# A change to a kernel

A Trainium2 kernel in raw Bass. Each change is traced through the code before it is run; then its result is given, and at the end why.

## The kernel

This version passes the check below. Parts that the changes do not touch are left out, as marked.

~~~python
import concourse.bass as bass
from concourse import mybir
from contextlib import ExitStack
PHASES = 8
B, S, D = 4, 512, 128
KC = 77
P = 128
NT = B * S // P
TB = 4
NB = NT // TB
EPS = 1e-5
NE = 8
H, HD = 16, 8
# ... lines 14 to 20 left out
NEG = -1e30
LH, LD = 8, 128
KEYS = S + KC
KP = KC + 1
XS = 4
# ... lines 26 to 28 left out
def build(nc, x_in, ctx_t, ctx_rows, mask0, mask1, mask2, attn_w, cols, rows, gates,
# ... lines 30 to 34 left out
    AX = mybir.AxisListType
    ds = bass.ds
    stack = ExitStack()
    with stack:
        def sb(name, shape, dt=f32):
            return stack.enter_context(nc.sbuf_tensor(name, shape, dt))
        def sem(name):
            return stack.enter_context(nc.semaphore(name))
        psum = stack.enter_context(nc.psum_tensor("psum", [P, 8 * 512], f32))
        def bank(n, width=512):
            return psum[:, n * 512:n * 512 + width]
        x = sb("x", [P, NT, D])
        xh = sb("xh", [P, NT * P], f32r)
        xl = sb("xl", [P, NT * P], f32r)
        xn = sb("xn", [P, NT, D])
        ident = sb("ident", [P, P])
        identb = sb("identb", [P, P], bf16)
        ones_row = sb("ones_row", [1, P])
        stats = sb("stats", [P, NT, 6])
        mv = sb("mv", [P, NT, 2])
# ... lines 55 to 57 left out
        rstd = sb("rstd", [P, NT])
        rtmp = sb("rtmp", [P, NT])
        rstd2 = sb("rstd2", [P, NT])
# ... lines 61 to 64 left out
        pcols = sb("pcols", [P, 8])
# ... lines 66 to 80 left out
        maskneg = sb("maskneg", [P, 3, NT, KC], bf16)
        seen = sb("seen", [P, B])
        smax = sb("smax", [P, 2, HG])
        shared = sb("shared", [P, 3 * NT * P])
        m0u = shared[:, 0:NT * KC // 4].bitcast(u8).rearrange("p (t k) -> p t k", k=KC)
        m1i = shared[:, 512:512 + B * KC].bitcast(i32).rearrange("p (b k) -> p b k", k=KC)
        m1f = shared[:, 1024:1024 + B * KC].rearrange("p (b k) -> p b k", k=KC)
        m2u = shared[:, 1536:1536 + TB * KC // 4].bitcast(u8).rearrange("p (t k) -> p t k", k=KC)
# ... lines 89 to 93 left out
        rden = sb("rden", [P, H])
        onorm = [sb(f"onorm{s}", [P, H, HD]) for s in range(2)]
        wraw = sb("wraw", [P, 3072])
        kf = wraw[:, 2560:2560 + B * KC]
# ... lines 98 to 104 left out
        hl = [hhl[:, (4 + s) * 512:(5 + s) * 512] for s in range(4)]
        yacc = xn[:, :, :].rearrange("p t d -> p (t d)")
# ... lines 107 to 128 stand in the diff
        xp5 = [[kb[:, 4096:4608], tails[0]], [tails[1], tails[2]]]
        kxh = [wh[:, 1024 + s * 640:1024 + s * 640 + S + KP] for s in range(2)]
# ... lines 131 to 135 left out
        xprob = [shared[:, s * 640:s * 640 + KEYS] for s in range(XS)]
        xdiag = [shared[:, XS * 640 + s * P:XS * 640 + (s + 1) * P] for s in range(XS)]
        xg = [shared[:, XS * 768 + s * 512:XS * 768 + (s + 1) * 512] for s in range(2)]
# ... lines 139 to 148 stand in the diff
        xn_ready, xT_ps, xh_done, xl_done = sem("xn_ready"), sem("xT_ps"), sem("xh_done"), sem("xl_done")
        x_done = sem("x_done")
# ... lines 151 to 153 left out
        mask_done = sem("mask_done")
        q_ps, q_evac, qh_done, q_ready = sem("q_ps"), sem("q_evac"), sem("qh_done"), sem("q_ready")
        vx_ps, vx_ready, kb_ready = sem("vx_ps"), sem("vx_ready"), sem("kb_ready")
        s_ready, s_used, p_ready = sem("s_ready"), sem("s_used"), sem("p_ready")
# ... lines 158 to 166 stand in the diff
        xw_in = [sem(f"xw_in{s}") for s in range(2)]
        pj_ps, pj_hi, pj_lo = sem("pj_ps"), sem("pj_hi"), sem("pj_lo")
        xs_ready, xs_max, x_exp, x_rec, x_norm = (
            sem("xs_ready"), sem("xs_max"), sem("x_exp"), sem("x_rec"), sem("x_norm"))
# ... lines 171 to 176 stand in the diff
        class Steps:
            def __init__(self, eng, s):
                self.eng, self.sem, self.base, self.n = eng, s, 0, 0
            def link(self, ins):
                self.n += 1
                ins.then_inc(self.sem, 1)
                self.eng.wait_ge(self.sem, self.base + self.n)
# ... lines 184 to 189 left out
        def experts(name, index, route, w_dram, count, unroll, chunks, gated, func):
# ... lines 191 to 198 left out
            f.cb_in = [sem(f"{name}_cb_in{s}") for s in range(unroll)] if route is not None else None
# ... lines 200 to 212 left out
        def weights_free(f):
            return 7 if f.index == 7 else f.index - 1
        def y_banks(f):
            return 2 if f.gated else 4
        def h_bank(f, k):
            return bank(H_BANKS[k % 4] if f.gated else k % 4)
        phases = []
        phases.append(("attn", 0))
        phases.append(("ffn", experts("f0", 1, 0, f0, NE, 2, 2, False, ACT.Gelu)))
        phases.append(("attn", 1))
        phases.append(("ffn", experts("f1", 3, None, f1, NE, 2, 4, True, ACT.Silu)))
        phases.append(("attn", 2))
        phases.append(("ffn", experts("f2", 5, 1, f2, NE + 1, 3, 4, False, ACT.Silu)))
# ... lines 226 to 250 stand in the diff
                    with sp.Fori(0, LH // 2) as i:
                        for s in range(2):
                            sp.wait_ge(x_split, i * 2 + (s + 1))
                            sp.dma_start(wraw[:, s * 512:(s + 1) * 512],
                                         xw[ds(i * 2 + s, 1), :, :].rearrange("e p n -> p (e n)")
                                         ).then_inc(xw_in[s], 16)
                if kind != "ffn":
# ... lines 258 to 267 stand in the diff
                    for s in range(f.U):
                        sp.wait_ge(f.split, i * f.U + (s + 1))
# ... lines 270 to 275 stand in the diff
                                     comb_dram[f.route][ds(i * f.U + s, 1), :].broadcast_to([P, NT * P])).then_inc(f.cb_in[s], 16)
            sp.wait_ge(x_done, len(phases))
            sp.dma_start(out.rearrange("b (t p) d -> p (b t) d", p=P), x[:]).then_inc(out_stored, 16)
            sp.wait_ge(out_stored, 16)
        @block.gpsimd
        def _(pool):
            st = Steps(pool, pool_step)
# ... lines 283 to 288 stand in the diff
            g.memset(cmask[:], 1.0)
            g.memset(spreadp[:], 0.0)
            g.memset(prows[:, 2, :], 0.0)
            st.link(g.memset(tri[:], 1.0))
            for m in (ident, identb):
# ... lines 294 to 307 left out
            st.link(g.affine_select(out=tri[:], in_=tri[:], compare_op=ALU.is_ge, fill=0.0, base=-1,
                                    pattern=[[1, NE], [-1, NE]], channel_multiplier=0))
            for s in range(2):
# ... lines 311 to 317 stand in the diff
                    with pool.Fori(0, 2) as i:
                        for s in range(2):
                            it = i + 2 * l
                            pool.wait_ge(s_ready, it * 32 + (CREDIT + 16 * (s + 1) - 32))
                            for src, dst in ((kh, kbh), (kl, kbl)):
                                ins = g.tensor_tensor(
                                    out=dst[s].rearrange("p (h k) -> p h k", h=H),
                                    in0=bcast(src[:, l, ds(i * 2 * KC + s * KC, KC)].bitcast(f32), H, 1),
                                    in1=bcast(hmask[:], KC, 2), op=ALU.mult)
                            ins.then_inc(kb_ready, 1)
# ... lines 328 to 333 stand in the diff
                            pool.wait_ge(xw_in[s], i * 16 + 16)
                            pool.wait_ge(xy_ready, i * 8 + 4 * (s + 1))
                            pool.sem_inc(pool_turn, 1)
                            g.tensor_scalar(raw[:, 0:P], raw[:, 0:P], LD ** -0.5, 1.0, ALU.mult, ALU.mult
                                            ).then_inc(x_scaled, 1)
                            pool.wait_ge(x_scaled, i * 2 + (s + 1))
                            pool.sem_inc(pool_turn, 1)
                            g.tensor_scalar(wh[:, w], raw, 1.0, 1.0, ALU.mult, ALU.mult).then_inc(x_split_hi, 1)
                            pool.wait_ge(x_split_hi, i * 2 + (s + 1))
                            g.tensor_tensor(out=wl[:, w], in0=raw, in1=wh[:, w].bitcast(f32),
                                            op=ALU.subtract).then_inc(x_split, 1)
                        split(0)
                        split(1)
                else:
                    for s in range(f.U):
# ... lines 349 to 354 stand in the diff
                            pool.wait_ge(f.w_in[s], i * 16 + 16)
                            pool.wait_ge(f.h_used, i * f.NK + (s + 1) * NB * f.nf)
                            pool.sem_inc(pool_turn, 1)
                            g.tensor_scalar(wh[:, sl], wraw[:, sl], 1.0, 1.0, ALU.mult, ALU.mult).then_inc(f.wsplit_hi, 1)
                            pool.wait_ge(f.wsplit_hi, i * f.U + (s + 1))
                            g.tensor_tensor(out=wl[:, sl], in0=wraw[:, sl], in1=wh[:, sl].bitcast(f32),
                                            op=ALU.subtract).then_inc(f.split, 1)
        @block.scalar
        def _(act):
            a = nc.scalar
            for l in range(3):
                act.wait_ge(k_free, l + 1)
                a.activation(kh[:, l, :], kf, ACT.Copy).then_inc(kh_done, 1)
            act.wait_ge(ctx_loaded, 32)
# ... lines 369 to 377 stand in the diff
                        act.wait_ge(xg_ready, b + 1)
                    else:
                        act.wait_ge(xT_ps, NB * n + b + 1)
                    a.activation(xh[:, b * 512:(b + 1) * 512], xg[b % 2] if kind == "wide" else bank(b), ACT.Copy
                                 ).then_inc(xh_done, 1)
                if kind == "wide":
                    with act.Fori(0, LH // 2) as i:
# ... lines 385 to 420 left out
                        act.sem_inc(act_turn, 1)
                        a.activation(xcur[:], xc[:, 0:3 * LH].rearrange("p (c h) -> p c h", h=LH)[:, :, ds(i * 2, 2)],
                                     ACT.Copy).then_inc(xcur_ready, 1)
# ... lines 424 to 438 left out
                if kind == "attn":
                    l, lo = f, (0 if f == 0 else 1)
                    with act.Fori(0, 2) as i:
                        it, io = i + 2 * l, i + 2 * lo
                        def prep(s):
                            act.wait_ge(q_evac, it * 2 + (s + 1))
                            a.activation(qh[s][:], qf, ACT.Copy).then_inc(qh_done, 1)
# ... lines 446 to 451 left out
                        def copy_oT(t):
                            act.wait_ge(ont_ready, io * 8 + (t + 1))
                            a.activation(oT, bank(6)[:, 0:P], ACT.Copy).then_inc(ot_done, 1)
# ... lines 455 to 468 left out
                if kind == "ffn":
                    if f.route is not None:
                        act.wait_ge(lsub_ready, f.route + 1)
                        a.activation(lexp[:], lsub[:], ACT.Exp).then_inc(lexp_ready, 1)
                        for b in range(NB):
# ... lines 474 to 479 stand in the diff
                        def func(k):
                            act.wait_ge(f.g_ready, i * f.NK + (k + 1))
                            if f.gated:
# ... lines 483 to 487 left out
                        def high(k):
                            if f.gated:
# ... lines 490 to 493 left out
                            a.activation(hh[k % 4], h_bank(f, k), ACT.Copy).then_inc(f.hh_done, 1)
# ... lines 495 to 498 left out
                                high(k - 1)
        @block.vector
# ... lines 501 to 519 stand in the diff
                if l:
                    dve.wait_ge(kl_done, l)
                if c is None:
                    ins = v.tensor_scalar(kf, bank(0, B * KC), HD ** -0.5, None, ALU.mult)
                else:
                    ins = v.tensor_scalar(kf, bank(0, B * KC), pcols[:, c + 1:c + 2], HD ** -0.5,
                                          ALU.add, ALU.mult)
                ins.then_inc(k_free, 1)
                dve.wait_ge(v_ps, l + 1)
                v.tensor_tensor(vall[:, l, :].rearrange("k (b d) -> k b d", b=B),
                                bank(1)[0:KC, :].rearrange("k (b d) -> k b d", b=B),
                                bcast(prows[0:KC, l, :], B, 1), ALU.add).then_inc(v_done, 1)
                dve.wait_ge(kh_done, l + 1)
                v.tensor_tensor(kl[:, l, :], kf, kh[:, l, :].bitcast(f32), ALU.subtract).then_inc(kl_done, 1)
            dve.wait_ge(wq_hi, 1)
            for l, c in enumerate((0, 4, 7)):
# ... lines 536 to 549 stand in the diff
                    st.link(v.tensor_tensor(vpe[rows, :], vpe[rows, :], scale, ALU.mult))
                    var = vpe[rows, :]
                st.link(v.tensor_scalar(vpe[rows, :], var, EPS, None, ALU.add))
                v.tensor_scalar(nhv[rows, :], vpe[rows, :], -0.5, None, ALU.mult)
                st.link(v.tensor_scalar(seed[rows, :], vpe[rows, :].bitcast(i32), 1, None, ALU.arith_shift_right))
                st.link(v.tensor_scalar(dst.bitcast(i32), seed[rows, :], -1.0, 1597463007.0, ALU.mult, ALU.add))
                for _ in range(3):
                    st.link(v.tensor_tensor(rtmp[rows, :], dst, dst, ALU.mult))
                    st.link(v.tensor_tensor(rtmp[rows, :], rtmp[rows, :], nhv[rows, :], ALU.mult))
                    st.link(v.scalar_tensor_tensor(dst, rtmp[rows, :], 1.5, dst, ALU.add, ALU.mult))
            def block_stats(b, added):
                dve.wait_ge(x_added, added)
                for t in range(TB):
                    v.bn_stats(stats[:, b * TB + t, :], x[:, b * TB + t, :]).then_inc(stats_done, 1)
            def back_to_x(nth, banks):
                for b in range(NB):
                    dve.wait_ge(yT_ps, NB * nth + b + 1)
                    xb = x[:, b * TB:(b + 1) * TB, :]
                    v.tensor_tensor(xb, xb, bank(banks[b]).rearrange("p (t d) -> p t d", d=D), ALU.add
                                    ).then_inc(x_added, 1)
                    if b:
# ... lines 571 to 599 stand in the diff
                    for t in range(NT):
                        ins = v.bn_stats(stats[:, t, :], x[:, t, :])
                    st.link(ins)
                else:
                    dve.wait_ge(stats_done, NT * n)
                for t in range(NT):
                    ins = v.bn_aggr(mv[:, t, :], stats[:, t, :])
                st.link(ins)
                rsqrt(rstd[:], mv[:, :, 1])
                if kind == "wide":
                    rsqrt(rstd2[:], mv[:, :, 1], rstd[:])
                    st.link(v.tensor_tensor(rstd[:], rstd[:], rstd2[:], ALU.mult))
# ... lines 612 to 616 left out
                def x_low(b):
                    if kind == "wide":
                        dve.wait_ge(xT_ps, NB * n + b + 1)
                        if b >= 2:
                            dve.wait_ge(xl_done, NB * n + b - 1)
                        v.tensor_scalar(xg[b % 2], bank(b), xc[:, 3 * LH + 3:3 * LH + 4],
                                        xc[:, 3 * LH + 4:3 * LH + 5], ALU.mult, ALU.add).then_inc(xg_ready, 1)
                    dve.wait_ge(xh_done, NB * n + b + 1)
                    v.tensor_tensor(xl[:, b * 512:(b + 1) * 512], xg[b % 2] if kind == "wide" else bank(b),
                                    xh[:, b * 512:(b + 1) * 512].bitcast(f32), ALU.subtract).then_inc(xl_done, 1)
# ... lines 627 to 632 left out
                if kind == "attn":
                    l, lo = f, (0 if f == 0 else 1)
                    if l == 0:
                        dve.sem_inc(s_used, CREDIT)
# ... lines 637 to 639 left out
                    with dve.Fori(0, 2) as i:
                        st.enter(i, per)
                        it, io = i + 2 * l, i + 2 * lo
                        def prep(s):
# ... lines 644 to 652 left out
                            v.tensor_tensor(ql[s][:], qf, qh[s][:].bitcast(f32), ALU.subtract).then_inc(q_ready, 1)
                            dve.wait_ge(vx_ps, it * 2 + (s + 1))
                            v.tensor_tensor(
# ... lines 656 to 658 left out
                                ALU.mult).then_inc(vx_ready, 1)
                        def shift(n):
# ... lines 661 to 663 left out
                            v.tensor_tensor(shifted[(n // 4) % 2][:, n % 4, :].rearrange("p (h k) -> p h k", h=HG),
                                            s3, bcast(smax[:, n % 2, :], KC, 2), ALU.subtract).then_inc(s_used, 1)
                        def norm(t):
# ... lines 667 to 675 left out
                            if l == 1:
                                dve.wait_ge(o_used, it * 8 + (t + 1))
                                xt = x[:, ds(i * 8 + t, 1), :]
                                v.tensor_tensor(xt, xt, onorm[t % 2][:].rearrange("p h d -> p (h d)").unsqueeze(1),
                                                ALU.add).then_inc(x_upd, 1)
# ... lines 681 to 684 left out
                        def update(t):
                            dve.wait_ge(out_ready, io * 8 + (t + 1))
                            xt = x[:, ds(i * 8 + t, 1), :]
                            v.tensor_tensor(xt, xt, bank(6)[:, P:2 * P].unsqueeze(1), ALU.add).then_inc(x_upd, 1)
# ... lines 689 to 705 left out
                        tile_stats(7)
# ... lines 707 to 714 stand in the diff
                            dve.wait_ge(pj_hi, w * 4 + (part + 1))
                            add, sub = ALU.add, ALU.subtract
                            if part == 0:
                                ins = v.scalar_tensor_tensor(ql[s][:], bank(0), xc[:, ds(i * 2 + u // NB, 1)],
                                                             qh[s][:].bitcast(f32), add, sub)
                            elif part == 1:
                                ins = v.scalar_tensor_tensor(kxl[s][:, 0:S], bank(0),
                                                             xc[:, ds(i * 2 + (u // NB + LH), 1)],
                                                             kxh[s][:, 0:S].bitcast(f32), add, sub)
                            elif part == 2:
                                v.scalar_tensor_tensor(kxl[s][:, S:S + KP], bank(0, KP),
                                                       xc[:, ds(i * 2 + (u // NB + LH), 1)],
# ... lines 727 to 737 left out
                        def inverse(m):
# ... lines 739 to 742 left out
                            v.reciprocal(xrd[:, z], xsum[:, z]).then_inc(x_rec, 1)
                            dve.wait_ge(x_rec, i * 32 + (m + 1))
                            v.tensor_scalar(xdiag[m % XS], ident[:], xrd[:, z], None, ALU.mult).then_inc(x_norm, 1)
# ... lines 746 to 755 left out
                        def attended_low(u):
                            dve.wait_ge(xo_hi, i * 8 + (u + 1))
                            v.scalar_tensor_tensor(oxl, bank(1), xc[:, ds(i * 2 + (u // NB + 2 * LH), 1)],
                                                   oxh.bitcast(f32), ALU.add, ALU.subtract).then_inc(xo_lo, 1)
                        def add_out(u):
# ... lines 761 to 764 left out
                            v.tensor_tensor(yb, yb, bank(1), ALU.add).then_inc(xy_used, 1)
                        for part in range(4):
                            part_low(0, part)
                        for u in range(8 + 2):
                            for qt in range(4):
# ... lines 770 to 779 left out
                                    attended_low(u - 1)
# ... lines 781 to 799 stand in the diff
                        st.link(v.tensor_tensor(tied[:], other, mine, ALU.is_equal))
                        st.link(v.tensor_tensor(tied[:], tied[:], bcast(tri[:], NT, 1), ALU.mult))
                        st.link(v.tensor_tensor(above[:], other, mine, ALU.is_gt))
                        st.link(v.tensor_tensor(above[:], above[:], tied[:], ALU.add))
                        st.link(v.tensor_reduce(rank[:], above[:], AX.X, ALU.add))
                        st.link(v.tensor_scalar(rank[:], rank[:], 2.0, None, ALU.is_lt))
                        dve.wait_ge(lexp_ready, f.route + 1)
                        st.link(v.tensor_tensor(comb[:], lexp[:], rank[:], ALU.mult))
# ... lines 808 to 820 stand in the diff
                            if f.gated:
                                dve.wait_ge(f.g_used, i * f.NK + (k + 3))
                                dve.wait_ge(f.u_ready, i * f.NK + (k + 1))
                                v.tensor_tensor(h_bank(f, k), act_out[k % 2][:], h_bank(f, k), ALU.mult
                                                ).then_inc(f.hf_done, 1)
                        def finish_low(k):
                            dve.wait_ge(f.hh_done, i * f.NK + (k + 1))
                            ins = v.tensor_tensor(hl[k % 4], h_bank(f, k), hh[k % 4].bitcast(f32), ALU.subtract)
                            ins.then_inc(f.h_ready, 1)
                        def result(s):
# ... lines 831 to 840 left out
                            v.tensor_tensor(yacc[:, sl], yacc[:, sl], y, ALU.add).then_inc(f.y_used, 1)
# ... lines 842 to 850 left out
                        while done < f.NS:
                            result(done)
# ... lines 853 to 859 stand in the diff
            def mm3(dst, lh, ll, rh, rl, start=True, stop=True):
                mm(dst, ll, rh, start=start, stop=False)
                mm(dst, lh, rl, start=False, stop=False)
                return mm(dst, lh, rh, start=False, stop=stop)
            pe.wait_ge(ctx_loaded, 32)
            for l, (ck, cv) in enumerate(((1, 2), (5, 6), (8, 9))):
                if l:
                    pe.wait_ge(k_free, l)
                mm(bank(0, B * KC), aw[:, ck * P:(ck + 1) * P], ctxT[:], start=True, stop=True).then_inc(k_ps, 1)
                if l:
                    pe.wait_ge(v_done, l)
                for b in range(B):
                    ins = mm(bank(1)[0:KC, b * D:(b + 1) * D], ctxT[:, b * KC:(b + 1) * KC],
                             aw[:, cv * P:(cv + 1) * P], start=True, stop=True)
                ins.then_inc(v_ps, 1)
# ... lines 875 to 885 stand in the diff
                    if banks[b] in banks[:b]:
                        pe.wait_ge(x_added, NB * nth + b - 1)
                    for t in range(TB):
                        ins = nc.tensor.transpose(bank(banks[b])[:, t * P:(t + 1) * P],
                                                  yacc[:, (b * TB + t) * P:(b * TB + t + 1) * P], ident[:])
                    ins.then_inc(yT_ps, 1)
            for n, (kind, f) in enumerate(phases):
                for b in range(NB):
                    pe.wait_ge(xn_ready, NB * n + b + 1)
                    for t in range(TB):
                        ins = nc.tensor.transpose(bank(b)[:, t * P:(t + 1) * P], xn[:, b * TB + t, :], ident[:])
                    ins.then_inc(xT_ps, 1)
                if kind == "attn":
                    l, lo = f, (0 if f == 0 else 1)
                    if l == 0:
                        pe.sem_inc(s_ready, CREDIT)
                        pe.wait_ge(wq_lo, 1)
                        pe.wait_ge(mask_done, 1)
                    pe.wait_ge(xl_done, NB * (n + 1))
                    with pe.Fori(0, 2) as i:
                        it, io = i + 2 * l, i + 2 * lo
                        def prep(s):
# ... lines 908 to 911 left out
                            mm3(bank(7), wqh[:, w], wql[:, w], xh[:, cur], xl[:, cur]).then_inc(q_ps, 1)
# ... lines 913 to 954 left out
                        def turn(t):
# ... lines 956 to 958 left out
                            nc.tensor.transpose(bank(6)[:, 0:P], onorm[t % 2][:].rearrange("p h d -> p (h d)"),
                                                ident[:]).then_inc(ont_ready, 1)
# ... lines 961 to 985 left out
                elif kind == "wide":
                    pe.wait_ge(xl_done, NB * (n + 1))
                    pe.sem_inc(xy_ready, 8)
                    with pe.Fori(0, LH // 2) as i:
# ... lines 990 to 992 left out
                        def project(u, part):
                            s, b, w = u % 2, u % NB, i * 8 + u
                            tk = slice(b * S, (b + 1) * S)
# ... lines 996 to 1048 left out
                        def out_product(u):
                            pe.wait_ge(xo_lo, i * 8 + (u + 1))
                            mm3(bank(1), *wt(u, 3), oxh, oxl).then_inc(xy_ready, 1)
                        for part in range(4):
                            project(0, part)
                        for u in range(8 + 2):
                            for qt in range(4):
# ... lines 1056 to 1064 left out
                                if u < 7:
                                    project(u + 1, qt)
# ... lines 1067 to 1084 stand in the diff
                        pe.wait_ge(comb_ready, r + 1)
                        for b in range(NB):
                            for t in range(TB):
                                ins = nc.tensor.transpose(bank(4 + b)[0:NE, t * P:(t + 1) * P],
# ... lines 1089 to 1094 stand in the diff
                            s, c = k // f.nf, k % f.nf
                            e, b = s // NB, s % NB
                            if b == 0 and c == 0:
                                pe.wait_ge(f.split, i * f.U + (f.U + e + 1))
                            tk = slice(b * 512, (b + 1) * 512)
                            w = slice(e * f.wc + c * P, e * f.wc + (c + 1) * P)
                            if f.gated:
# ... lines 1102 to 1104 left out
                            mm3(bank(k % 2 if f.gated else k % 4), wh[:, w], wl[:, w], xh[:, tk], xl[:, tk]).then_inc(f.g_ready, 1)
                            if f.gated:
                                w = slice(w.start + f.nf * P, w.stop + f.nf * P)
                                pe.wait_ge(f.h_ready, i * f.NK + (k + 1))
                                mm3(bank(H_BANKS[k % 4]), wh[:, w], wl[:, w], xh[:, tk], xl[:, tk]).then_inc(f.u_ready, 1)
                        def down(k):
                            s, c = k // f.nf, k % f.nf
                            e = s // NB
                            o = e * f.wc + (2 if f.gated else 1) * f.nf * P + c * P
# ... lines 1114 to 1117 left out
                            mm(dst, wl[:, o:o + P], hh[k % 4], start=(c == 0), stop=False)
                            mm(dst, wh[:, o:o + P], hl[k % 4], start=False, stop=False)
                            ins = mm(dst, wh[:, o:o + P], hh[k % 4], start=False, stop=(c == f.nf - 1))
                            ins.then_inc(f.h_used, 1)
                        for k in range(f.NK + LAG):
                            if k < f.NK:
# ... lines 1124 to 1130 stand in the diff
    import numpy as _np
    import concourse.bacc as _bacc
# ... lines 1133 to 1179 left out
~~~

## The check

Each version is built for the chip and then run in the instruction-level simulator with its race detector on. The run must end, and the outputs must be finite and agree with the reference within bounds. A version can fail by a data race, a semaphore race, a deadlock, NaN or inf, wrong values, a read of memory that it has not written, or a refusal by the build. The simulator fills memory that was never written with NaN and refuses most reads of bytes that still belong to an earlier tile.

## Change 1, to the kernel above

~~~diff
--- before.py
+++ after.py
@@ -107,22 +107,23 @@
         combs = [shared[:, s * NT * P:(s + 1) * NT * P] for s in range(3)]
         gw = sb("gw", [P, 3, NE])
         gwg = sb("gwg", [P, NE])
-        gh = sb("gh", [P, 3, NE], f32r)
-        gl = sb("gl", [P, 3, NE], f32r)
+        ghl = sb("ghl", [P, 3, 2 * NE], f32r)
+        gh, gl = ghl[:, :, 0:NE], ghl[:, :, NE:2 * NE]
         betaB = sb("betaB", [P, P])
         gbias = sb("gbias", [P, NE])
         logits = sb("logits", [P, NT, NE])
         lmax = sb("lmax", [P, NT])
         lsub = sb("lsub", [P, NT, NE])
         lexp = sb("lexp", [P, NT, NE])
-        tri = sb("tri", [P, NE, NE])
-        above = xn[:, 0:TB * 2, :].rearrange("p t d -> p (t d)").rearrange("p (t a b) -> p t a b", a=NE, b=NE)
-        tied = xn[:, TB * 2:, :].rearrange("p t d -> p (t d)").rearrange("p (t a b) -> p t a b", a=NE, b=NE)
+        tri = sb("tri", [P, NE, NE], bf16)
+        above = shared[:, 2048:2048 + NT * NE * NE // 2].bitcast(bf16).rearrange("p (t a b) -> p t a b", a=NE, b=NE)
+        tied = shared[:, 3072:3072 + NT * NE * NE // 2].bitcast(bf16).rearrange("p (t a b) -> p t a b", a=NE, b=NE)
         rank = sb("rank", [P, NT, NE])
         xc = sb("xc", [P, 3 * LH + 5])
         xcur = sb("xcur", [P, 3, 2])
         crow = wraw[0:KC, 2048:2048 + B * D].rearrange("k (b d) -> k b d", b=B)
         media = sb("media", [P, 2, B * KP], f32r)
+        med_full = shared[:, 2 * NT * P:2 * NT * P + B * KC]
         mh, ml = media[:, 0, :], media[:, 1, :]
         tails = [wl[:, 1024 + n * 512:1024 + (n + 1) * 512] for n in range(4)]
         xp4 = [[kb[:, 0:2048], kb[:, 2048:4096]], [hhl[:, 0:2048], hhl[:, 2048:4096]]]
@@ -139,10 +140,11 @@
         oxh, oxl = [k[:, :, :].rearrange("p l k -> p (l k)")[:, 0:S] for k in (kh, kl)]
         wsum = sb("wsum", [P, NT])
         comb = sb("comb", [P, NT, NE])
-        combT = xn[0:NE, :, :].rearrange("e t d -> e (t d)")
+        combT = shared[0:NE, 0:NT * P]
         one_rows = sb("one_rows", [NT, P])
         comb_dram = [nc.dram_tensor(f"comb_dram{n}", [NE + 1, NT * P], f32, kind="Internal").ap() for n in range(3)]
         x_loaded, ctx_loaded, small_loaded = sem("x_loaded"), sem("ctx_loaded"), sem("small_loaded")
+        mask_loaded, late_loaded = sem("mask_loaded"), sem("late_loaded")
         out_stored = sem("out_stored")
         consts = sem("consts")
         dve_step, act_step, pool_step = sem("dve_step"), sem("act_step"), sem("pool_step")
@@ -158,9 +160,9 @@
         pt_ready, pt_done, pv_done = sem("pt_ready"), sem("pt_done"), sem("pv_done")
         o_used, ont_ready, ot_done, out_ready, x_upd = (
             sem("o_used"), sem("ont_ready"), sem("ot_done"), sem("out_ready"), sem("x_upd"))
-        lg_ps, lsub_ready, lexp_ready, comb_ready, combT_ps, combT_done, comb_stored, gate_ps = (
+        lg_ps, lsub_ready, lexp_ready, comb_ready, combT_ps, combT_done, comb_stored, gate_done = (
             sem("lg_ps"), sem("lsub_ready"), sem("lexp_ready"), sem("comb_ready"), sem("combT_ps"),
-            sem("combT_done"), sem("comb_stored"), sem("gate_ps"))
+            sem("combT_done"), sem("comb_stored"), sem("gate_done"))
         xg_ready, med_ready, med_ps, med_hi, med_lo, med_f = (
             sem("xg_ready"), sem("med_ready"), sem("med_ps"), sem("med_hi"), sem("med_lo"), sem("med_f"))
         x_split, x_split_hi, x_scaled = sem("x_split"), sem("x_split_hi"), sem("x_scaled")
@@ -171,6 +173,7 @@
         xt_ready, xt_hi, xt_lo = sem("xt_ready"), sem("xt_hi"), sem("xt_lo")
         xo_ready, xo_hi, xo_lo, xy_ready, xy_used = (
             sem("xo_ready"), sem("xo_hi"), sem("xo_lo"), sem("xy_ready"), sem("xy_used"))
+        yacc_zero, yacc_clear = sem("yacc_zero"), sem("yacc_clear")
         stats_done = sem("stats_done")
         yT_ps, x_added, pool_turn, act_turn, xcur_ready = (
             sem("yT_ps"), sem("x_added"), sem("pool_turn"), sem("act_turn"), sem("xcur_ready"))
@@ -226,25 +229,25 @@
         phases.append(("wide", None))
         phases.append(("ffn", experts("f3", 7, 2, f3, NE, 2, 4, True, ACT.Silu)))
         phases = phases[:PHASES]
-        FF = {1: 0, 3: 1, 5: 2, 6: 3, 7: 4}
+        FF = {2: 0, 4: 1, 6: 2, 7: 3, 8: 4}
         block = stack.enter_context(nc.Block())
         def bcast(ap, n, at):
             ap = ap.unsqueeze(at)
             return ap.broadcast_to([n if d == at else size for d, size in enumerate(ap.shape)])
         @block.sync
         def _(sp):
-            sp.dma_start(x[:], x_in.rearrange("b (t p) d -> p (b t) d", p=P)).then_inc(x_loaded, 16)
             sp.dma_start(ctxT[:], ctx_t).then_inc(ctx_loaded, 16)
             sp.dma_start(aw[:], attn_w).then_inc(ctx_loaded, 16)
             sp.dma_start(pcols[:], cols).then_inc(small_loaded, 16)
             sp.dma_start(prows[:, 0:2, :], bcast(rows[0:2, :], P, 0)).then_inc(small_loaded, 16)
             sp.dma_start(worow[:], rows[2:3, :]).then_inc(small_loaded, 16)
-            sp.dma_start(xc[:], xcols).then_inc(small_loaded, 16)
-            sp.dma_start(crow, ctx_rows.rearrange("b k d -> k b d")).then_inc(small_loaded, 16)
-            sp.dma_start(gw[:], gates.rearrange("p (n e) -> p n e", n=3)).then_inc(small_loaded, 16)
-            sp.dma_start(m0u, mask0.rearrange("b o (t p) k -> p (b o t) k", p=P)).then_inc(small_loaded, 16)
-            sp.dma_start(m1i, bcast(mask1, P, 0)).then_inc(small_loaded, 16)
-            sp.dma_start(m2u, mask2.rearrange("b o (t p) k -> p (b o t) k", p=P)).then_inc(small_loaded, 16)
+            sp.dma_start(m0u, mask0.rearrange("b o (t p) k -> p (b o t) k", p=P)).then_inc(mask_loaded, 16)
+            sp.dma_start(m1i, bcast(mask1, P, 0)).then_inc(mask_loaded, 16)
+            sp.dma_start(m2u, mask2.rearrange("b o (t p) k -> p (b o t) k", p=P)).then_inc(mask_loaded, 16)
+            sp.dma_start(x[:], x_in.rearrange("b (t p) d -> p (b t) d", p=P)).then_inc(x_loaded, 16)
+            sp.dma_start(gw[:], gates.rearrange("p (n e) -> p n e", n=3)).then_inc(late_loaded, 16)
+            sp.dma_start(xc[:], xcols).then_inc(late_loaded, 16)
+            sp.dma_start(crow, ctx_rows.rearrange("b k d -> k b d")).then_inc(late_loaded, 16)
             for kind, f in phases:
                 if kind == "wide":
                     sp.wait_ge(x_done, 6)
@@ -258,10 +261,9 @@
                     continue
                 routed = f.route is not None
                 if routed:
-                    sp.wait_ge(combT_done, NB * (f.route + 1))
-                    sp.dma_start(comb_dram[f.route][0:NE, :], combT[:]).then_inc(comb_stored, 16)
-                    sp.dma_start(comb_dram[f.route][NE, :].rearrange("(a n) -> a n", n=P), one_rows[:]).then_inc(comb_stored, 16)
-                    sp.wait_ge(comb_stored, 32 * (f.route + 1))
+                    sp.wait_ge(consts, 1)
+                    sp.dma_start(comb_dram[f.route][NE, :].rearrange("(a n) -> a n", n=P), one_rows[:]
+                                 ).then_inc(comb_stored, 16)
                 if f.index > 1:
                     sp.wait_ge(x_done, weights_free(f))
                 with sp.Fori(0, f.iters) as i:
@@ -270,6 +272,8 @@
                         sp.dma_start(wraw[:, s * f.wc:(s + 1) * f.wc],
                                      f.w[ds(i * f.U + s, 1), :, :].rearrange("e p n -> p (e n)")
                                      ).then_inc(f.w_in[s], 16)
+                    if routed:
+                        sp.wait_ge(comb_stored, 32 * (f.route + 1))
                     for s in range(f.U if routed else 0):
                         sp.wait_ge(f.y_used, i * f.NS + (s + 1) * NB)
                         sp.dma_start(combs[s],
@@ -283,6 +287,7 @@
             g = nc.gpsimd
             g.memset(ident[:], 0.0)
             g.memset(identb[:], 0.0)
+            g.memset(media[:].bitcast(f32), 0.0)
             g.memset(ones_row[:], 1.0)
             g.memset(one_rows[:], 1.0)
             g.memset(hmask[:], 1.0)
@@ -311,7 +316,11 @@
                 last = g.tensor_copy(vx[s][:, :, :, HD:VC],
                                      cmask[:].rearrange("r j g h -> r j (g h)").unsqueeze(3))
             last.then_inc(consts, 1)
-            for kind, f in phases:
+            def clear_yacc(n):
+                pool.wait_ge(xT_ps, NB * (n + 1))
+                pool.sem_inc(pool_turn, 1)
+                g.memset(yacc, 0.0).then_inc(yacc_zero, 1)
+            for n, (kind, f) in enumerate(phases):
                 if kind == "attn":
                     l = f
                     pool.wait_ge(kl_done, l + 1)
@@ -328,6 +337,10 @@
                 elif kind == "wide":
                     pool.sem_inc(x_split, 2)
                     pool.wait_ge(x_done, 6)
+                    clear_yacc(n)
+                    pool.wait_ge(yacc_zero, FF[n + 1] + 1)
+                    pool.sem_inc(pool_turn, 1)
+                    g.tensor_scalar(yacc, yacc, xc[:, 3 * LH:3 * LH + 1], 1.0, ALU.add, ALU.mult).then_inc(yacc_clear, 1)
                     with pool.Fori(0, LH // 2) as i:
                         def split(s):
                             raw, w = wraw[:, s * 512:(s + 1) * 512], slice(s * 512, (s + 1) * 512)
@@ -349,6 +362,7 @@
                         pool.sem_inc(f.split, 1)
                     if f.index > 1:
                         pool.wait_ge(x_done, weights_free(f))
+                    clear_yacc(n)
                     with pool.Fori(0, f.iters) as i:
                         for s in range(f.U):
                             sl = slice(s * f.wc, (s + 1) * f.wc)
@@ -369,9 +383,6 @@
             for l, c in enumerate((0, 4, 7)):
                 ins = a.activation(wqh[:, l * P:(l + 1) * P], aw[:, c * P:(c + 1) * P], ACT.Copy)
             ins.then_inc(wq_hi, 1)
-            act.wait_ge(med_f, 1)
-            a.activation(mh.rearrange("p (b k) -> p b k", b=B)[:, :, 0:KC],
-                         xg[0][:, 0:B * KC].rearrange("p (b k) -> p b k", b=B), ACT.Copy).then_inc(med_hi, 1)
             for n, (kind, f) in enumerate(phases):
                 for b in range(NB):
                     if kind == "wide":
@@ -474,6 +485,12 @@
                             act.wait_ge(combT_ps, NB * f.route + b + 1)
                             a.activation(combT[:, b * 512:(b + 1) * 512], bank(4 + b)[0:NE, :], ACT.Copy
                                          ).then_inc(combT_done, 1)
+                        act.wait_ge(combT_done, NB * (f.route + 1))
+                        a.dma_start(comb_dram[f.route][0:NE, :], combT).then_inc(comb_stored, 16)
+                        if f.route == 0:
+                            act.wait_ge(med_f, 1)
+                            a.activation(mh.rearrange("p (b k) -> p b k", b=B)[:, :, 0:KC],
+                                         med_full.rearrange("p (b k) -> p b k", b=B), ACT.Copy).then_inc(med_hi, 1)
                     if f.gated:
                         act.sem_inc(f.g_used, 2)
                     with act.Fori(0, f.iters) as i:
@@ -501,19 +518,8 @@
         def _(dve):
             v = nc.vector
             st = Steps(dve, dve_step)
-            dve.wait_ge(small_loaded, 16 * 9)
-            v.tensor_scalar(maskneg[:, 0], m0u, NEG, None, ALU.mult)
-            st.link(v.tensor_scalar(m1f, m1i, 0.0, None, ALU.is_gt))
-            v.tensor_reduce(seen[:], m1f, AX.X, ALU.min)
-            for b in range(B):
-                v.tensor_scalar(maskneg[:, 1, b * TB:(b + 1) * TB], bcast(m1f[:, b], TB, 1), NEG, None, ALU.mult)
-            for b in range(B):
-                ins = v.tensor_scalar(maskneg[:, 2, b * TB:(b + 1) * TB], m2u, -NEG, NEG, ALU.mult, ALU.add)
-            st.link(ins)
-            st.link(v.tensor_scalar(seen[:], seen[:], -1.0, 1.0, ALU.mult, ALU.add))
-            st.link(v.reciprocal(rden[:, 0:B], seen[:]))
-            v.tensor_tensor(seen[:], seen[:], rden[:, 0:B], ALU.mult).then_inc(mask_done, 1)
             dve.wait_ge(ctx_loaded, 32)
+            dve.wait_ge(small_loaded, 48)
             dve.wait_ge(consts, 1)
             for l, c in enumerate((0, 2, None)):
                 dve.wait_ge(k_ps, l + 1)
@@ -536,14 +542,26 @@
                 ins = v.tensor_tensor(wql[:, l * P:(l + 1) * P], aw[:, c * P:(c + 1) * P],
                                       wqh[:, l * P:(l + 1) * P].bitcast(f32), ALU.subtract)
             ins.then_inc(wq_lo, 1)
-            dve.wait_ge(small_loaded, 16 * 9)
+            dve.wait_ge(mask_loaded, 48)
+            v.tensor_scalar(maskneg[:, 0], m0u, NEG, None, ALU.mult)
+            st.link(v.tensor_scalar(m1f, m1i, 0.0, None, ALU.is_gt))
+            v.tensor_reduce(seen[:], m1f, AX.X, ALU.min)
+            for b in range(B):
+                v.tensor_scalar(maskneg[:, 1, b * TB:(b + 1) * TB], bcast(m1f[:, b], TB, 1), NEG, None, ALU.mult)
+            for b in range(B):
+                ins = v.tensor_scalar(maskneg[:, 2, b * TB:(b + 1) * TB], m2u, -NEG, NEG, ALU.mult, ALU.add)
+            st.link(ins)
+            st.link(v.tensor_scalar(seen[:], seen[:], -1.0, 1.0, ALU.mult, ALU.add))
+            st.link(v.reciprocal(rden[:, 0:B], seen[:]))
+            v.tensor_tensor(seen[:], seen[:], rden[:, 0:B], ALU.mult).then_inc(mask_done, 1)
+            dve.wait_ge(late_loaded, 48)
             st.link(v.tensor_scalar(gwg[:], gw[:, 0, :], pcols[:, 4:5], None, ALU.mult))
             v.tensor_copy(gh[:, 0, :], gwg[:])
             st.link(v.tensor_copy(gh[:, 1:3, :], gw[:, 1:3, :]))
             v.tensor_tensor(gl[:, 0, :], gwg[:], gh[:, 0, :].bitcast(f32), ALU.subtract)
             st.link(v.tensor_tensor(gl[:, 1:3, :], gw[:, 1:3, :], gh[:, 1:3, :].bitcast(f32), ALU.subtract))
             st.link(v.memset(betaB[:], 1.0))
-            v.tensor_scalar(betaB[:], betaB[:], pcols[:, 5:6], None, ALU.mult).then_inc(gate_ps, 1)
+            v.tensor_scalar(betaB[:], betaB[:], pcols[:, 5:6], None, ALU.mult).then_inc(gate_done, 1)
             def rsqrt(dst, var, scale=None, rows=slice(0, P)):
                 if scale is not None:
                     st.link(v.tensor_tensor(vpe[rows, :], var, scale, ALU.mult))
@@ -571,29 +589,29 @@
                         block_stats(b - 1, NB * nth + b)
                 block_stats(NB - 1, NB * (nth + 1))
                 dve.sem_inc(x_done, 1)
-            KB = slice(0, KC)
-            for b in range(B):
-                ins = v.bn_stats(stats[KB, b, :], crow[:, b, :])
-            st.link(ins)
-            st.link(v.memset(mv[:], 1.0))
-            for b in range(B):
-                ins = v.bn_aggr(mv[KB, b, :], stats[KB, b, :])
-            st.link(ins)
-            rsqrt(rstd[KB, :], mv[KB, :, 1], rows=KB)
-            for b in range(B):
-                ins = v.tensor_scalar(crow[:, b, :], crow[:, b, :], mv[KB, b, 0:1], rstd[KB, b:b + 1],
-                                      ALU.subtract, ALU.mult)
-            ins.then_inc(med_ready, 1)
-            st.link(v.memset(media[:].bitcast(f32), 0.0))
-            st.link(v.tensor_scalar(xc[:, 0:LH], xc[:, 0:LH], LD ** -0.5, None, ALU.mult))
-            dve.wait_ge(med_ps, 1)
-            v.tensor_scalar(xg[0][:, 0:B * KC], bank(2, B * KC), xc[:, 3 * LH + 1:3 * LH + 2],
-                            xc[:, 3 * LH + 2:3 * LH + 3], ALU.mult, ALU.add).then_inc(med_f, 1)
-            dve.wait_ge(med_hi, 1)
-            mid = [m.rearrange("p (b k) -> p b k", b=B)[:, :, 0:KC] for m in (mh, ml)]
-            v.tensor_tensor(mid[1], xg[0][:, 0:B * KC].rearrange("p (b k) -> p b k", b=B), mid[0].bitcast(f32),
-                            ALU.subtract).then_inc(med_lo, 1)
-            dve.wait_ge(med_lo, 1)
+            def normalise_context():
+                KB = slice(0, KC)
+                for b in range(B):
+                    ins = v.bn_stats(stats[KB, b, :], crow[:, b, :])
+                st.link(ins)
+                st.link(v.memset(mv[:], 1.0))
+                for b in range(B):
+                    ins = v.bn_aggr(mv[KB, b, :], stats[KB, b, :])
+                st.link(ins)
+                rsqrt(rstd[KB, :], mv[KB, :, 1], rows=KB)
+                for b in range(B):
+                    ins = v.tensor_scalar(crow[:, b, :], crow[:, b, :], mv[KB, b, 0:1], rstd[KB, b:b + 1],
+                                          ALU.subtract, ALU.mult)
+                ins.then_inc(med_ready, 1)
+                st.link(v.tensor_scalar(xc[:, 0:LH], xc[:, 0:LH], LD ** -0.5, None, ALU.mult))
+                dve.wait_ge(med_ps, 1)
+                v.tensor_scalar(med_full, bank(2, B * KC), xc[:, 3 * LH + 1:3 * LH + 2],
+                                xc[:, 3 * LH + 2:3 * LH + 3], ALU.mult, ALU.add).then_inc(med_f, 1)
+                dve.wait_ge(med_hi, 1)
+                mid = [m.rearrange("p (b k) -> p b k", b=B)[:, :, 0:KC] for m in (mh, ml)]
+                v.tensor_tensor(mid[1], med_full.rearrange("p (b k) -> p b k", b=B), mid[0].bitcast(f32),
+                                ALU.subtract).then_inc(med_lo, 1)
+                dve.wait_ge(med_lo, 1)
             dve.wait_ge(x_loaded, 16)
             for n, (kind, f) in enumerate(phases):
                 if n == 0:
@@ -707,8 +725,7 @@
                     st.leave(2)
                     dve.sem_inc(x_done, 1)
                 elif kind == "wide":
-                    st.link(v.memset(yacc, 0.0))
-                    st.link(v.tensor_scalar(yacc, yacc, xc[:, 3 * LH:3 * LH + 1], None, ALU.add))
+                    dve.wait_ge(yacc_clear, 1)
                     with dve.Fori(0, LH // 2) as i:
                         def part_low(u, part):
                             s, w = u % 2, i * 8 + u
@@ -781,19 +798,20 @@
                                 if u >= 2 and qt == 0:
                                     add_out(u - 2)
                         dve.wait_ge(xy_used, i * 8 + 8)
-                    back_to_x(FF[6], (6, 7, 6, 7))
+                    back_to_x(FF[7], (6, 7, 6, 7))
                 else:
                     if f.route is not None:
                         if f.route == 0:
                             rsqrt(rstd2[:], mv[:, :, 1], rstd[:])
                         dve.wait_ge(lg_ps, f.route + 1)
-                        lp = bank(4, NT * NE).rearrange("p (t e) -> p t e", e=NE)
+                        lp, lq = [bank(4, NT * 2 * NE).rearrange("p (t e) -> p t e", e=2 * NE)[:, :, h * NE:(h + 1) * NE]
+                                  for h in range(2)]
+                        st.link(v.tensor_copy(logits[:], lp))
+                        st.link(v.tensor_tensor(logits[:], logits[:], lq, ALU.add))
                         if f.route == 0:
                             v.tensor_copy(gbias[:], bank(4)[:, 256:256 + NE])
-                            st.link(v.tensor_tensor(logits[:], lp, bcast(rstd2[:], NE, 2), ALU.mult))
+                            st.link(v.tensor_tensor(logits[:], logits[:], bcast(rstd2[:], NE, 2), ALU.mult))
                             st.link(v.tensor_tensor(logits[:], logits[:], bcast(gbias[:], NT, 1), ALU.add))
-                        else:
-                            st.link(v.tensor_copy(logits[:], lp))
                         st.link(v.tensor_reduce(lmax[:], logits[:], AX.X, ALU.max))
                         v.tensor_tensor(lsub[:], logits[:], bcast(lmax[:], NE, 2), ALU.subtract).then_inc(lsub_ready, 1)
                         mine, other = bcast(logits[:], NE, 3), bcast(logits[:], NE, 2)
@@ -808,13 +826,13 @@
                         st.link(v.tensor_reduce(wsum[:], (lexp if f.route == 0 else comb)[:], AX.X, ALU.add))
                         st.link(v.reciprocal(wsum[:], wsum[:]))
                         v.tensor_tensor(comb[:], comb[:], bcast(wsum[:], NE, 2), ALU.mult).then_inc(comb_ready, 1)
+                    if f.route == 0:
+                        normalise_context()
                     if f.gated:
                         dve.sem_inc(f.hf_done, 2)
                     dve.sem_inc(f.h_ready, 4)
                     dve.sem_inc(f.y_used, f.NS)
-                    if f.route is not None:
-                        dve.wait_ge(comb_stored, 32 * (f.route + 1))
-                    st.link(v.memset(yacc, 0.0))
+                    dve.wait_ge(yacc_zero, FF[n + 1] + 1)
                     with dve.Fori(0, f.iters) as i:
                         st.enter(i, f.NS if f.route is not None else 0)
                         def low(k):
@@ -853,7 +871,7 @@
                             done += 1
                         dve.wait_ge(f.y_used, i * f.NS + 2 * f.NS)
                     st.leave(f.iters)
-                    back_to_x(FF[f.index], (6, 7, 6, 7) if f.gated else (4, 5, 6, 7))
+                    back_to_x(FF[f.index + 1], (6, 7, 6, 7) if f.gated else (4, 5, 6, 7))
         @block.tensor
         def _(pe):
             mm = nc.tensor.matmul
@@ -875,11 +893,6 @@
             pe.wait_ge(k_free, 3)
             pe.wait_ge(v_done, 3)
             pe.wait_ge(consts, 1)
-            pe.wait_ge(med_ready, 1)
-            for b in range(B):
-                ins = nc.tensor.transpose(bank(2)[:, b * KC:(b + 1) * KC], crow[:, b, :], ident[0:KC, 0:KC])
-            ins.then_inc(med_ps, 1)
-            pe.wait_ge(med_lo, 1)
             def yacc_back(nth, banks, ready):
                 for b in range(NB):
                     ready(b)
@@ -1067,18 +1080,20 @@
                                 if u >= 2 and qt == 0:
                                     out_product(u - 2)
                         pe.wait_ge(xy_used, i * 8 + 8)
-                    yacc_back(FF[6], (6, 7, 6, 7), lambda b: None)
+                    yacc_back(FF[7], (6, 7, 6, 7), lambda b: None)
                 else:
                     if f.route is None:
                         pe.wait_ge(xl_done, NB * (n + 1))
                     else:
-                        pe.wait_ge(gate_ps, 1)
+                        pe.wait_ge(gate_done, 1)
                         r = f.route
                         for t in range(NT):
                             if t % TB == 0:
                                 pe.wait_ge(xl_done, NB * n + t // TB + 1)
                             tk = slice(t * P, (t + 1) * P)
-                            ins = mm3(bank(4)[:, t * NE:(t + 1) * NE], xh[:, tk], xl[:, tk], gh[:, r, :], gl[:, r, :])
+                            o = t * 2 * NE
+                            mm(bank(4)[:, o:o + 2 * NE], xh[:, tk], ghl[:, r, :], start=True, stop=False)
+                            ins = mm(bank(4)[:, o:o + NE], xl[:, tk], gh[:, r, :], start=False, stop=True)
                         if r == 0:
                             ins = mm(bank(4)[:, 256:256 + NE], betaB[:], gw[:, 0, :], start=True, stop=True)
                         ins.then_inc(lg_ps, 1)
@@ -1089,6 +1104,12 @@
                                                           comb[:, b * TB + t, :], ident[:])
                             ins.then_inc(combT_ps, 1)
                         pe.wait_ge(combT_done, NB * (r + 1))
+                        if r == 0:
+                            pe.wait_ge(med_ready, 1)
+                            for b in range(B):
+                                ins = nc.tensor.transpose(bank(2)[:, b * KC:(b + 1) * KC], crow[:, b, :], ident[0:KC, 0:KC])
+                            ins.then_inc(med_ps, 1)
+                            pe.wait_ge(med_lo, 1)
                     pe.sem_inc(f.h_used, f.NK)
                     with pe.Fori(0, f.iters) as i:
                         def up(k):
@@ -1124,7 +1145,7 @@
                                 up(k)
                             if k >= LAG:
                                 down(k - LAG)
-                    yacc_back(FF[f.index], (6, 7, 6, 7) if f.gated else (4, 5, 6, 7),
+                    yacc_back(FF[f.index + 1], (6, 7, 6, 7) if f.gated else (4, 5, 6, 7),
                               lambda b: pe.wait_ge(f.y_used, f.NS * (f.iters + 1) - (NB - 1 - b)))
 _OUTS = [((4, 512, 128), 'float32')]
 def kernel(**inputs):
~~~

### Trace

1. The diff in order.
- `gh`, `gl` become halves of `ghl`; `tri`, `above`, `tied` become bf16, the last two in `shared` at 2048 and 3072; `med_full` is `shared[4096:4404]`; `combT` is `shared[0:8, 0:2048]`.
- New semaphores: `mask_loaded`, `late_loaded`, `yacc_zero`, `yacc_clear`; `gate_ps` is renamed `gate_done`.
- The `FF` keys shift by one.
- SP splits its former `small_loaded` loads over three semaphores and stores only `one_rows` to `comb_dram`; ACT now stores `combT`.
- GpSimd clears `media` and `yacc`, and adds the bias in the wide phase.
- DVE builds the masks after K/V; `normalise_context` moves into f0.
- PE gates with two matmuls per tile; context transposes move into f0.

2. Load counts. `small_loaded` has pcols, prows, worow: 48, and DVE waits 48. `mask_loaded` has m0u, m1i, m2u: 48, waited 48. `late_loaded` has gw, xc, crow: 48, waited 48. Each wait needs the full total, so no partial DMA count can satisfy it. K/V needs pcols and prows only, both under the first wait. `gw`, `xc` and `crow` are first touched after the third.

3. Masks run later. Could attention start without them? PE keeps `pe.wait_ge(mask_done, 1)` before its attention loop, and DVE issues them before any `xn`. m0u covers 0..308, m1i 512..820, m1f 1024..1332, m2u 1536..1613 of `shared`: disjoint.

4. Gate matmuls. NT=16, NE=8. Tile 0 writes columns 0..15 with start, then 0..7 without. Tile 7 uses 112..127; tile 15 uses 240..255. `gbias` is at 256..263. Does a later start clear a half that still needs adding? The Trainium skill's PSUM page says `first_mm` clears the bits of the whole bank and keeps the data; each tile's adding matmul follows its own start directly, so its bits are set. The right half gets xh·gl, the left xh·gh+xl·gh. The right half never sees `stop=True`; that page says the last flag has no effect on the chip.

5. DVE reads `lp` by a linked copy, then `logits + lq`: one PSUM input each. Route 0 scales both halves by `rstd2` and adds `gbias`, so the sum is complete.

6. Ranking. `above` is 1024 bf16 elements, 2048..2559; `tied` 3072..3583. Values are 0 and 1, the sum at most 1, and the reduction writes f32 `rank` with counts up to 7. bf16 holds these. `tri` is built by linked memset and affine_select before `consts`, and DVE waits `consts`.

7. Does `combT` meet `combs`? ACT writes `shared[0:8, 0:2048]`, waits `combT_done` at 4(r+1), then issues its DMA. SP loads `combs[0]` only after `comb_stored >= 32(r+1)`. Route 0 needs one_rows 16 plus combT 16 =32; route 1: 64; route 2: 96. Can route 1's `one_rows` fill route 0's count? SP issues it after its own f0 loop, which already waited 32. `combs[1]` at 2048..4095 overlaps `above` and `tied`, but their last reads precede `comb_ready`, which precedes that store.

8. The dropped DVE wait on `comb_stored` protected `combT` inside `xn`. It is no longer there, so clearing `xn` needs only the transposes finished.

9. Clearing. `clear_yacc(n)` waits `xT_ps >= 4(n+1)`. n=1: 8; n=3: 16; n=5: 24; n=6: 28; n=7: 32. DVE wrote `xn` before `xn_ready`, PE read it before `xT_ps`; the memset follows both. Counts awaited are `FF[n+1]+1`: n=1→1, 3→2, 5→3, 6→4, 7→5, matching the five clears. `back_to_x` with FF[2]=0, FF[4]=1, FF[6]=2, FF[7]=3, FF[8]=4 keeps the old numbers.

10. Wide phase. GpSimd waits `yacc_zero >= 4`, then adds `xc` column 24. Were those bytes loaded? `x_done >= 6` comes from DVE after `late_loaded`. DVE scales only columns 0..7, in f0. DVE then waits `yacc_clear`. SP's first `x_split >= 1` is met by `sem_inc(x_split, 2)` before the clear, so no cycle. SBUF operands and a pointer scalar suit GpSimd.

11. Does the FFN clear block progress? In f0, `f.split` gets its 2 first, then the clear waits `xT_ps >= 8`, which PE reaches without GpSimd's split. DVE's accumulation waits for `yacc_zero`; its earlier steps do not feed GpSimd's wait. No loop.

12. `normalise_context` in f0. Does it destroy live statistics? `rstd2` and logits are already computed; `xl_done` shows the `xn` values were transposed. `stats`, `mv`, `rstd` are rewritten for the next phase after `back_to_x`. `vpe`, `rtmp` are linked. These are closed by DVE order and the links.

13. `crow` is `wraw[0:77, 2048:2560]`. f0 weights: U=2, down offset nf·P=256, two chunks, so wc=512 and 0..1023 is filled. `kf` begins at 2560. f1 fills all 3072 but waits `x_done >= 2`, past f0. Uses of this strip in omitted lines are not visible.

14. The handshake: DVE `med_ready` → PE, past `combT_done` 4, transposes into bank 2 → `med_ps` → DVE `med_f` → ACT, past its store, `med_hi` → DVE `med_lo` → PE. ACT needs nothing later. Bank 2's older readers ended by `xl_done` 8; `up(2)` rewrites it after `med_lo`. `med_full` starts at 4096, beyond the two `combs` slots f0 uses.

15. `media` is cleared by GpSimd before `consts`; DVE waited on `consts`, and ACT's write follows `med_f` from DVE. The pad columns stay zero and written.

16. Same-engine neighbours. The GpSimd memset and its add on `yacc` have a wait between. The ACT copy and DMA have the `combT_done` wait between. The unlinked `gbias` copy is followed by a linked multiply before the add uses it.

17. The riskiest new access is the GpSimd clear of `xn`, closed by `pool.wait_ge(xT_ps, NB * (n + 1))`; next is `combT` under `combs[0]`, closed by SP's `comb_stored` wait. The half-finished accumulation group and hidden aliases leave modest doubt. The forecast is a pass.

Verdict before the run: it passes the check (chance of passing: 80 in 100).

### Result

The version passed the check.

## Why change 1 passed

A near version deadlocked:

~~~text
DeadlockException: Deadlock detected!
simulate(): machine quiescent with 18 timeline(s) still parked — deadlock:
  The program has branches, so an instruction said to be still to come may never run.
  Core 0: DVE is stuck at I-1490 (RegisterMove, just before kernel.py:849): yacc_zero (Sem177) is 0 and must be >= 1. Nothing found on this core adds to it.
  Core 0: ACT is stuck at I-547 (Activation, kernel.py:506): f0_g_ready (Sem191) is 4 and must be >= 5. PE I-2566 (Matmult, kernel.py:884) adds 1 on each pass of its loop, and PE is stuck in that loop at I-2593; 15 more instructions would add to it.
  Core 0: SP is stuck at I-2800 (FusedRegOps, just before kernel.py:281): f0_y
~~~

From that version to this one (the hunks that bear on the fault; 4 others are left out):

~~~diff
--- before.py
+++ after.py
@@ -2,5 +2,5 @@
 from concourse import mybir
 from contextlib import ExitStack
-PHASES = 2
+PHASES = 8
 B, S, D = 4, 512, 128
 KC = 77
@@ -367,4 +363,5 @@
                     if f.index > 1:
                         pool.wait_ge(x_done, weights_free(f))
+                    clear_yacc(n)
                     with pool.Fori(0, f.iters) as i:
                         for s in range(f.U):
~~~

The change moves the zeroing of `yacc` from DVE to GpSimd, so DVE's `dve.wait_ge(yacc_zero, FF[n + 1] + 1)` needs exactly one clear per FFN or wide phase. In the FFN branch that increment comes from the call `clear_yacc(n)`, placed before `pool.Fori(0, f.iters)`. Its body ends in `g.memset(yacc, 0.0).then_inc(yacc_zero, 1)`. The counts awaited are 1, 2, 3, 4 and 5 for n = 1, 3, 5, 6 and 7, and five calls supply them.

The near version lacks that FFN call. It also has `PHASES = 2`, so only attention 0 and f0 exist and the wide branch, which holds the only other call in the passing version, is not built. The message says this: `yacc_zero` is 0, must be >= 1, and "Nothing found on this core adds to it". DVE therefore never enters its f0 loop. ACT is parked at `f0_g_ready` 4 of 5, with PE stuck in its own loop, likely downstream of DVE.

The deciding rule, that a wait needs an increment that is actually issued, comes from code and message. The clear's placement is also sound. `pool.wait_ge(xT_ps, NB * (n + 1))` puts it after the last transposes of `xn`, and `combT`, `above` and `tied` now lie in `shared`, so the clear cannot erase them.

On a chip. No chip run of this version is shown, and a pass in the simulator leaves that open.

The trace in hindsight. The forecast was right. Step 9 decided it: recounted, `xT_ps` thresholds 8, 16, 24, 28, 32 and `yacc_zero` thresholds 1 to 5 match the five clears. Step 11 rightly excluded a cycle through `f.split`. Its clause that DVE's earlier steps do not feed GpSimd's wait is false: DVE writes `xn`, which leads through `xn_ready` and PE's transposes to `xT_ps`. Those writes come before DVE's wait on `yacc_zero`, so there is still no cycle.

Step 12 is false in part: "`stats`, `mv`, `rstd` are rewritten for the next phase after `back_to_x`". `stats` is rewritten inside `back_to_x`, by `block_stats`. `mv` and `rstd` do follow it, and the conclusion stands.

Step 13 inferred the f0 width 512 from the down offset, since the line defining `wc` is left out, and it left other uses of the `crow` strip open. The pass settles for the checker both that alias doubt and the gate group whose right half gets no `stop=True`.

To carry over. When a buffer clear moves to another engine behind a counting semaphore, check that each phase branch which waits has a call that issues the increment, and that the awaited count equals the calls so far. Then check that the clear follows the last reader of everything sharing those bytes.
